# A change to a kernel

A Trainium2 kernel in raw Bass. Each change is traced through the code before it is run; then its result is given, and at the end why.

## The inputs

From the reference program:

~~~python
kernel_name = 'mk_decoder_postln_d1_seqx_r4_370b8a'
~~~

The reference program's inputs, by name, type and shape:

~~~text
x: float32 [2, 512, 1024]
ctx_4096: float32 [2, 1024, 1024]
L0_attn_w_q: float32 [1024, 4096]
L0_attn_w_k: float32 [1024, 1024]
L0_attn_w_v: float32 [1024, 1024]
L0_attn_w_o: float32 [4096, 1024]
L0_attn_w_lq: float32 [1024, 256]
L0_attn_w_lk: float32 [256, 4096]
L0_attn_w_lv: float32 [1024, 4096]
L0_attn_w_lo: float32 [4096, 1024]
L0_xattn_x1_scale: float32 [1]
L0_xattn_x1_zp: float32 [1]
L0_xattn_x2_scale: float32 [1]
L0_xattn_x2_zp: float32 [1]
L0_ffn_weight: float32 [1024, 1024]
~~~

## The kernel

This version passes the check below. Parts that the changes do not touch are left out, as marked.

~~~python
from contextlib import ExitStack
import numpy as np
import concourse.bass as bass
from concourse import mybir
ALU = mybir.AluOpType
ACT = mybir.ActivationFunctionType
F32 = mybir.dt.float32
F32R = mybir.dt.float32r
BF16 = mybir.dt.bfloat16
RMAX = bass.bass_isa.ReduceOp.max
P = 128
B, S, D = 2, 512, 1024
H, KVH, HD = 32, 8, 128
HG = H // KVH
LAT = 256
SC = 1024
FFN = 1024
KT = D // P
TT = S // P
N = 512
EPS = 1e-5
THETA = 10000.0
SCALE = 1.0 / float(np.sqrt(HD))
MASKED = -3.0e38
QMIN, QMAX = 0.0, 255.0
ROUND = 1.5 * 2.0 ** 23
FP8_MAX, ABS_EPS = 448.0, 1e-12
C_LK, C_KV, C_Q, C_LV, C_PREV, C_OWN, CHUNKS = 0, 2, 6, 14, 22, 30, 38
C_LQ = 4
C_TAIL = 8
PER_BATCH = C_LQ + KVH * CHUNKS + C_TAIL
RAW, SPLIT = 4, 6
AHEAD = 4
RAW_SLOT = [c % 4 if c < 32 else (c - 32) % 3 for c in range(CHUNKS)]
SPLIT_SLOT = [c % 6 if c < 18 else (c - 18) % 5 for c in range(CHUNKS)]
LQ_POS, TAIL_POS = 8, 0
FIRST_PARTS = [(0, 1), (2, 3), (4, 5), (6,), (7,), (8,), (), (9,), (), (10,), (), (11,), (12,), (13,), (14,), (15,)]
NEXT_PARTS = [(0,), (1,), (2, 3), (4,), (5, 6), (7, 8), (), (9,), (), (10,), (), (11,), (12,), (13,), (14,), (15,)]
CROSS_PARTS = {1: (0, 0), 2: (0, 1), 3: (1, 0), 4: (1, 1)}
UNITS = 8
ROPES = 2 * HG + 1
TRI = [(3, 0, 0, 512), (2, 1, 512, 384), (0, 1, 896, 128), (1, 2, 1024, 256)]
PT = [(0, 0, 0, 512), (1, 1, 512, 384), (3, 1, 896, 128), (2, 2, 1024, 256)]
SPW = 1280
PT_BANKS = [(0, 0, 512), (1, 512, 512), (2, 1024, 256)]
def positions():
    one = [LQ_POS + c for c in range(C_LQ)] + list(range(CHUNKS)) * KVH + [TAIL_POS + c for c in range(C_TAIL)]
    return one * B
def distances(slots):
    last, out = {}, []
    for n, p in enumerate(positions()):
        s = slots[p]
        out.append(n - last[s] if s in last else 0)
        last[s] = n
    return out
def nth_use():
    count, out = {}, []
    for p in positions():
        s = RAW_SLOT[p]
        count[s] = count.get(s, 0) + 1
        out.append(count[s])
    return out
RAW_BACK, SPLIT_BACK, RAW_USE = distances(RAW_SLOT), distances(SPLIT_SLOT), nth_use()
RAW_PER_GROUP = [RAW_SLOT.count(s) for s in range(RAW)]
def chunk(b, g, c):
    return b * PER_BATCH + C_LQ + g * CHUNKS + c
def program(nc, wstream, xt, x, ctxt, wf, cos, sin, mask, ident, quant, out):
    ctx = ExitStack()
    with ctx:
        def sem(name):
            return ctx.enter_context(nc.semaphore(name))
        r_dram = nc.dram_tensor("r_scratch", (2, P, TT, N), F32, kind="Internal").ap()
        q2_dram = nc.dram_tensor("q2_scratch", (2 * B * KT, P, N), BF16, kind="Internal").ap()
        wf_hi_dram, wf_lo_dram = (nc.dram_tensor(n, (2 * KT, P, N), F32, kind="Internal").ap()
                                  for n in ("wf_hi_scratch", "wf_lo_scratch"))
        NT = B * TT
        def sb(name, shape, dt, stack=ctx):
            return stack.enter_context(nc.sbuf_tensor(name, shape, dt))
# ... lines 79 to 97 left out
            v_hi, v_lo = (sb(n, [P, TT, HD], F32R, mem) for n in ("v_hi", "v_lo"))
# ... lines 99 to 108 left out
        def at(kb, name, shape, dt):
            with ExitStack() as mem:
                if kb:
                    sb(f"ahead_of_{name}", [P, 256 * kb], F32, mem)
                return sb(name, shape, dt, mem)
# ... lines 114 to 116 left out
        wf_hi, wf_lo = at(0, "wf_hi", [P, KT, FFN], F32R), at(32, "wf_lo", [P, KT, FFN], F32R)
# ... lines 118 to 125 left out
        def tile(i):
            return xs[:, i] if i < TT else acc[:, i - TT]
        def product_of(t):
            return parked_0[:] if t == 0 else parked[:, t - 1]
        IS1, IS2, Z1, Z2, RZ1, RZ2, D1, D2, S12, KD, ND1, ND2 = range(12)
        XS, WS, INV, C1, C2, C3, EPS_AT, W_PART, W_RUN, W_ALL, X_PART, X_ALL, NRZ1 = range(12, 25)
        def col(c):
            return sc[:, c:c + 1]
# ... lines 134 to 138 left out
        BANK_A = [ctx.enter_context(nc.psum_tensor(f"bank_a{i}", [P, N], F32)) for i in range(4)]
        BANK_B = [ctx.enter_context(nc.psum_tensor(f"bank_b{i}", [P, N], F32)) for i in range(4)]
# ... lines 141 to 168 left out
        pT_hi_done, pT_lo_done = sem("pT_hi_done"), sem("pT_lo_done")
        o_ready, o_hi_done, o_lo_done = sem("o_ready"), sem("o_hi_done"), sem("o_lo_done")
        part_ready = sem("part_ready")
        added = sem("added")
# ... lines 173 to 185 left out
        wf_out, wf_hi_in, wf_lo_in = sem("wf_out"), sem("wf_hi_in"), sem("wf_lo_in")
# ... lines 187 to 208 left out
        def wait(eng, s, value):
            if not isinstance(value, int) or value > 0:
                eng.wait_ge(s, value)
        def bank_done(s, G, t, used):
            return (s, 3 * G + t + 1) if t < 3 else (chunk_used, used)
        def load_x(eng, b, quarter):
            if quarter >= 2:
                eng.wait_ge(x_lo_done, 4 * b + quarter - 1)
            eng.dma_start(x_raw[quarter % 2], xt[b, :, 1024 * quarter:1024 * (quarter + 1)])\
               .then_inc(x_in[quarter % 2], 16)
        block = ctx.enter_context(nc.Block())
        @block.sync
        def _(sp):
            def load(b, g, c, pos, n):
                slot = RAW_SLOT[pos]
                if RAW_BACK[n]:
                    sp.wait_ge(lo_done, chunk(b, g, c) - RAW_BACK[n] + 1)
                row = chunk(0, g, c)
                sp.dma_start(w_raw[:, slot], wstream[row]).then_inc(raw_in[slot], 16)
            def store_split(m):
                sp.wait_ge(piece_lo_done, m + 1)
                sp.sem_inc(piece_turn, 1)
                sp.dma_start(wf_hi_dram[m], piece_hi[:].bitcast(F32)).then_inc(wf_out, 16)
                sp.dma_start(wf_lo_dram[m], stage_w[:]).then_inc(wf_out, 16)
            def load_wf(b, g, j):
                G = g + KVH * b
                if b == 0:
                    wait(sp, w_part_done, 2 * G + j)
                elif j or not isinstance(g, int) or g:
                    sp.wait_ge(wf_out, 64 * g + 32 * j)
                else:
                    sp.wait_ge(w_part_done, 2 * KVH)
                sp.sem_inc(piece_turn, 1)
                sp.dma_start(stage_w[:], wf[2 * g + j]).then_inc(wf_in, 16)
            def pieces(b, g, c):
                G = g + KVH * b
                if c == 0 and b and not (isinstance(g, int) and g == 0):
                    store_split(2 * g - 1)
                if c == 1:
                    wait(sp, q2_done, 2 * G)
                    sp.sem_inc(piece_turn, 1)
                    sp.dma_start(stage[:], ctxt[2 * G]).then_inc(stage_in, 16)
                if c == 4:
                    load_wf(b, g, 0)
                if c in (14, 30):
                    j = (14, 30).index(c)
                    sp.wait_ge(q2_done, 2 * G + j + 1)
                    sp.sem_inc(piece_turn, 1)
                    sp.dma_start(q2_dram[2 * G + j], stage_q[:]).then_inc(q2_out, 16)
                    if j == 0:
                        sp.dma_start(stage[:], ctxt[2 * G + 1]).then_inc(stage_in, 16)
                if c == 22 and b:
                    store_split(2 * g)
                if c == 25:
                    load_wf(b, g, 1)
            def load_split(to, of, k, s):
                sp.dma_start(to[:, k].bitcast(F32).rearrange("p (h n) -> p h n", h=2),
                             of[2 * k:2 * k + 2].rearrange("h p n -> p h n")).then_inc(s, 16)
            sp.dma_start(qv[:], quant).then_inc(qv_in, 16)
            for quarter in range(4):
                load_x(sp, 0, quarter)
                load(0, 0, quarter - C_LQ, LQ_POS + quarter, chunk(0, 0, quarter - C_LQ))
            for b in range(B):
                last = KVH - 1 if b == B - 1 else KVH
                for c in range(CHUNKS):
                    load(b, 0, c, c, chunk(b, 0, c))
                    if b == 0 and c == 1:
                        for table, src in ((cos_sb, cos), (sin_sb, sin), (ident_sb, ident), (mask_sb, mask)):
                            sp.dma_start(table[:], src).then_inc(consts_in, 16)
                    if b == 0 and c == 16:
                        sp.dma_start(acc[:].rearrange("p t n -> p (t n)"), x[0]).then_inc(acc_in, 16)
                    pieces(b, 0, c)
                with sp.Fori(1, last) as g:
                    for c in range(CHUNKS):
                        load(b, g, c, c, chunk(b, 1, c))
                        pieces(b, g, c)
                if b + 1 < B:
                    for c in range(C_TAIL):
                        load(b, KVH, c, TAIL_POS + c, chunk(b, KVH, c))
                    for c in range(C_LQ):
                        load(b + 1, 0, c - C_LQ, LQ_POS + c, chunk(b + 1, 0, c - C_LQ))
            b = B - 1
            for c in range(CHUNKS):
                load(b, KVH - 1, c, c, chunk(b, 1, c))
                pieces(b, KVH - 1, c)
                if c == C_OWN:
                    sp.wait_ge(chunk_used, chunk(b, KVH - 1, C_PREV))
                    sp.wait_ge(wf_out, 32 * (2 * KT - 2))
                    for k in range(KT - 1):
                        load_split(wf_hi, wf_hi_dram, k, wf_hi_in)
            for c in range(C_TAIL // 2):
                load(b, KVH, c, TAIL_POS + c, chunk(b, KVH, c))
            store_split(2 * KT - 1)
            sp.wait_ge(scores_ready, 4 * UNITS * KVH * B)
            for h in range(2):
                sp.dma_start(xs[:, :, N * h:N * (h + 1)], r_dram[h]).then_inc(xs_in, 16)
            sp.wait_ge(wf_out, 32 * 2 * KT)
            load_split(wf_hi, wf_hi_dram, KT - 1, wf_hi_in)
            for c in range(C_TAIL // 2, C_TAIL):
                load(b, KVH, c, TAIL_POS + c, chunk(b, KVH, c))
                for k in (2 * c - C_TAIL, 2 * c - C_TAIL + 1):
                    load_split(wf_lo, wf_lo_dram, k, wf_lo_in)
            sp.wait_ge(chunk_used, B * PER_BATCH)
            sp.wait_ge(q2_out, 16 * 2 * KVH * B)
            for n in range(KT // 2):
                sp.dma_start(q2[:, 2 * n:2 * n + 2].rearrange("p a (h n) -> p (a h) n", h=2),
                             q2_dram[2 * KT * b + 4 * n:2 * KT * b + 4 * n + 4].rearrange("h p n -> p h n")
                             ).then_inc(q2_in, 16)
            for i in range(NT):
                sp.wait_ge(y_done, i + 1)
                sp.dma_start(out[i // TT, i % TT], tile(i)).then_inc(y_out, 16)
            sp.wait_ge(y_out, 16 * NT)
        @block.gpsimd
        def _(pool):
            def low(b, g, c, pos):
                pool.wait_ge(hi_done, chunk(b, g, c) + 1)
                r, s = RAW_SLOT[pos], SPLIT_SLOT[pos]
                nc.gpsimd.tensor_tensor(w_lo[:, s], w_raw[:, r], w_hi[:, s].bitcast(F32),
                                        ALU.subtract).then_inc(lo_done, 1)
            def add_columns(b, G, j):
                pool.wait_ge(q2_done, 2 * G + j + 1)
                pool.wait_ge(cols_added, 2 * G + j + b + 1)
                nc.gpsimd.tensor_tensor(col_part[:, j], col_part[:, j], stage_q[:], ALU.add).then_inc(cols_added, 1)
            def piece_low(m):
                pool.wait_ge(piece_hi_done, m + 1)
                nc.gpsimd.tensor_tensor(stage_w[:].bitcast(F32R), stage_w[:], piece_hi[:].bitcast(F32),
                                        ALU.subtract).then_inc(piece_lo_done, 1)
            def add_corr(i, corr):
                pool.wait_ge(sums_added, i + 1)
                pool.wait_ge(corr_done, 2 * (i // TT) + 2)
                nc.gpsimd.tensor_tensor(acc[:, i % TT], acc[:, i % TT], corr[:], ALU.add).then_inc(corr_added, 1)
            def group(b, g, first):
                G = g + KVH * b
                for c in range(CHUNKS):
                    low(b, g, c, c)
                    if c == 6 and first and b:
                        pool.wait_ge(w_run_done, 2 * KVH)
                        nc.gpsimd.partition_all_reduce(col(W_ALL), col(W_RUN), P, RMAX).then_inc(w_all, 1)
                    if c == 12 and first:
                        wait(pool, colsum_ready, 2 * b)
                        nc.gpsimd.memset(col_part[:], 0.0).then_inc(cols_added, 1)
                    if c in (16, 28):
                        add_columns(b, G, (16, 28).index(c))
                    if b and first and C_PREV <= c < C_PREV + TT:
                        add_corr(c - C_PREV, corr0)
                    if b and c in (17, 33):
                        piece_low(2 * g + (17, 33).index(c))
            for b in range(B):
                for c in range(C_LQ):
                    low(b, 0, c - C_LQ, LQ_POS + c)
                group(b, 0, True)
                with pool.Fori(1, KVH) as g:
                    group(b, g, False)
                for c in range(C_TAIL):
                    low(b, KVH, c, TAIL_POS + c)
            for t in range(TT):
                add_corr(TT + t, corr1)
            pool.wait_ge(x_max, 1)
            nc.gpsimd.partition_all_reduce(col(X_ALL), col(X_PART), P, RMAX).then_inc(x_all, 1)
        @block.scalar
        def _(act):
            def high(b, g, c, pos, n):
                r, s = RAW_SLOT[pos], SPLIT_SLOT[pos]
                steps = g - n[0]
                act.wait_ge(raw_in[r], 16 * (RAW_USE[n[1]] + steps * RAW_PER_GROUP[r]))
                if SPLIT_BACK[n[1]]:
                    act.wait_ge(chunk_used, chunk(b, g, c) - SPLIT_BACK[n[1]] + 1)
                nc.scalar.activation(w_hi[:, s], w_raw[:, r], ACT.Copy).then_inc(hi_done, 1)
            def high_ahead(b, g, c, table_g):
# ... lines 378 to 398 left out
            def rotated_high(G, i, hi):
                act.wait_ge(rope_sum, ROPES * G + i + 1)
                nc.scalar.activation(hi, rope_a[i % 2], ACT.Copy).then_inc(rope_hi, 1)
            def exponentials(G, u):
                for i, (_, _, at, w) in enumerate(TRI):
                    act.wait_ge(masked, 4 * (UNITS * G + u) + i + 1)
                    part = probs[:, u % 2, at:at + w]
                    nc.scalar.activation(part, part, ACT.Exp, bias=row_min[:, u % 2, i:i + 1], scale=-1.0,
                                         accum_out=row_sum[:, u % 2, i:i + 1]).then_inc(exped, 1)
            def pT_high(G, u):
                for i, (bank, at, w) in enumerate(PT_BANKS):
                    act.wait_ge(pT_ready, 3 * (UNITS * G + u) + i + 1)
                    nc.scalar.activation(pT_hi[:, at:at + w], BANK_B[bank][:, 0:w], ACT.Copy).then_inc(pT_hi_done, 1)
            def o_high(G, u):
                act.wait_ge(o_ready, UNITS * G + u + 1)
                nc.scalar.activation(o_hi[:, u], BANK_B[3][:], ACT.Copy).then_inc(o_hi_done, 1)
            def root_of_x1(b, t):
                n = TT * b + t
                act.wait_ge(ln_moments, n + 1)
                act.wait_ge(scalars, 1)
                nc.scalar.activation(spread[:, n:n + 1], moments[:, n, 1:2], ACT.Sqrt,
                                     bias=col(EPS_AT)).then_inc(ln_root, 1)
            def shift_piece(G, j):
                act.wait_ge(stage_in, 16 * (2 * G + j + 1))
                act.wait_ge(scalars, 1)
                nc.scalar.activation(stage[:], stage[:], ACT.Identity, bias=qv[:, 3:4],
                                     scale=col(IS2)).then_inc(affine, 1)
            def piece_high(m):
                act.wait_ge(w_clipped, m + 1)
                wait(act, wf_out, 32 * m)
                nc.scalar.activation(piece_hi[:], stage_w[:], ACT.Copy).then_inc(piece_hi_done, 1)
# ... lines 430 to 453 left out
            def copy_q1T(i):
                act.wait_ge(q1T_ready, i + 1)
                bank = BANK_A[i] if i < TT else BANK_B[i % 2]
                to = q1T[:, i] if i < TT else q1T_1[:, i % 2]
                if i >= TT + 2:
                    act.wait_ge(cross_ready, 2 * TT + 2 * (i - TT - 1))
                nc.scalar.activation(to, bank[:].bitcast(BF16), ACT.Copy).then_inc(q1T_done, 1)
            def load_q2_0():
                act.wait_ge(chunk_used, PER_BATCH)
                act.wait_ge(q2_out, 16 * 2 * KVH)
                for h in range(2):
                    of = q2_dram[0:2 * KT].rearrange("(k h) p n -> h p k n", h=2)
                    act.dma_start(q2_0[h][:], of[h]).then_inc(q2_0_in[h], 16)
            def store_r(h):
                act.wait_ge(r_stats, TT * (h + 1))
                act.dma_start(r_dram[h], acc[:, :, N * h:N * (h + 1)]).then_inc(r_out, 16)
            def load_acc(h):
                act.wait_ge(r_out, 16 * (h + 1))
                of = x[1].rearrange("p (t n) -> p t n", t=TT)
                act.dma_start(acc[:, :, N * h:N * (h + 1)], of[:, :, N * h:N * (h + 1)]).then_inc(acc_in, 16)
            def crossed(c):
                if c == 3:
                    load_q2_0()
                if c in (12, 13):
                    shift_x1(c - 12)
                if c in (14, 15):
                    centre_q1(c - 14)
                    shift_x1(c - 12)
                if c in (16, 17):
                    centre_q1(c - 14)
                    add_sums(2 * (c - 16))
                    add_sums(2 * (c - 16) + 1)
                if c == C_PREV:
                    for t in range(TT):
                        copy_q1T(t)
                if c in (28, 30):
                    load_acc((28, 30).index(c))
                if c in (26, 28):
                    store_r((26, 28).index(c))
            def group(b, g, tg):
                G = g + KVH * b
                for c in range(CHUNKS):
                    high_ahead(b, g, c, tg)
                    if c == 1 and tg:
                        o_high(G - 1, UNITS - 1)
                    if 2 <= c < 6:
                        rotated_high(G, c - 2, lk_hi[:, c - 2])
                    if c == 6:
                        act.wait_ge(chunk_used, chunk(b, g, C_Q))
                        nc.scalar.activation(v_raw, BANK_B[1][:], ACT.Copy).then_inc(v_copied, 1)
                    if c == 7:
                        rotated_high(G, 4, k_hi[:])
                    if c == 9:
                        act.wait_ge(vT_ready, G + 1)
                        nc.scalar.activation(v_hi[:].rearrange("p t n -> p (t n)"), BANK_B[2][:],
                                             ACT.Copy).then_inc(v_hi_done, 1)
                    if c in (8, 19):
                        shift_piece(G, (8, 19).index(c))
                    if b and not tg and c < C_PREV:
                        crossed(c)
                    if 15 <= c < 19:
                        rotated_high(G, c - 10, q_hi[:, c - 15])
                    if c == C_PREV:
                        for t in range(TT):
                            act.wait_ge(*bank_done(lv_ready, G, t, chunk(b, g, C_PREV)))
                            nc.scalar.activation(lv_hi[:, t], BANK_B[t][:], ACT.Copy).then_inc(lv_hi_done, 1)
                        if b and not tg:
                            crossed(c)
                            act.wait_ge(corr_added, TT)
                        exponentials(G, 0)
                    if c == C_PREV + 1:
                        exponentials(G, 1)
                    if c > C_PREV + 1:
                        u = (c - C_PREV - 2) // 2
                        if c % 2 == 0:
                            pT_high(G, u)
                        else:
                            o_high(G, u)
                            exponentials(G, u + 2) if u + 2 < UNITS else None
                        if b and not tg:
                            crossed(c)
                    if b and c in (12, 29):
                        piece_high(2 * g + (12, 29).index(c))
                pT_high(G, UNITS - 1)
            for b in range(B):
                if b == 0:
                    for quarter in range(4):
                        split_x(0, quarter)
                        high(0, 0, quarter - C_LQ, LQ_POS + quarter, (0, chunk(0, 0, quarter - C_LQ)))
                for c in range(C_LQ):
                    high(b, 0, c, c, (0, chunk(b, 0, c)))
                if b:
                    for t in range(TT):
                        root_of_x1(b - 1, t)
                for l in range(2):
                    act.wait_ge(*((chunk_used, chunk(b, 0, 0)) if l else (lq_ready, b + 1)))
                    nc.scalar.activation(lq_hi[:, l], BANK_A[l][:], ACT.Copy).then_inc(lq_hi_done, 1)
                group(b, 0, 0)
                with act.Fori(1, KVH) as g:
                    group(b, g, 1)
                o_high(KVH * (b + 1) - 1, UNITS - 1)
                if b + 1 < B:
                    for c in range(C_TAIL):
                        high_ahead(b, KVH, c, KVH)
                        if c in (0, 2, 4, 6):
                            split_x(b + 1, c // 2)
            def root(i, n):
                act.wait_ge(moments_ready, n + 1)
                nc.scalar.activation(spread[:, i:i + 1], moments[:, i, 1:2], ACT.Sqrt,
                                     bias=col(EPS_AT)).then_inc(roots_ready, 1)
            def apply_layernorm(i):
                act.wait_ge(shifts_ready, i + 1)
                if i == 0:
                    act.wait_ge(xs_in, 32)
                nc.scalar.activation(tile(i), tile(i), ACT.Identity, bias=shift[:, i:i + 1],
                                     scale=spread[:, i:i + 1]).then_inc(x2_done, 1)
            def x2T_high(i):
                for half in range(2):
                    act.wait_ge(x2T_ready, 2 * i + half + 1)
                    nc.scalar.activation(x2T_hi[i // TT][:, i % TT, N * half:N * (half + 1)],
                                         BANK_B[2 * (i % 2) + half][:], ACT.Copy).then_inc(x2T_hi_done, 1)
            def park(t):
                act.wait_ge(ffn_ready, 2 * t + 2)
                for half in range(2):
                    nc.scalar.activation(product_of(t)[:, N * half:N * (half + 1)],
                                         BANK_A[2 * (t % 2) + half][:], ACT.Copy).then_inc(ffn_parked, 1)
            b = B - 1
            high_ahead(b, KVH, 0, KVH)
            for i in range(TT):
                root(i, i)
            high_ahead(b, KVH, 1, KVH)
            high_ahead(b, KVH, 2, KVH)
            apply_layernorm(0)
            high_ahead(b, KVH, 3, KVH)
            apply_layernorm(1)
            x2T_high(0)
            x2T_high(1)
            apply_layernorm(2)
            apply_layernorm(3)
            x2T_high(2)
            x2T_high(3)
            for t in range(TT):
                root_of_x1(b, t)
            shift_x1(TT)
            shift_x1(TT + 1)
            centre_q1(TT)
            add_sums(TT)
            shift_x1(TT + 2)
            park(0)
            copy_q1T(TT)
            centre_q1(TT + 1)
            add_sums(TT + 1)
            shift_x1(TT + 3)
# ... lines 607 to 635 left out
        def _(dve):
# ... lines 637 to 646 left out
            def rotated_low(G, i, hi, lo):
                dve.wait_ge(rope_hi, ROPES * G + i + 1)
                nc.vector.tensor_tensor(lo, rope_a[i % 2], hi.bitcast(F32), ALU.subtract).then_inc(rope_lo, 1)
            def mask_scores(G, u):
                for i, (_, bank, at, w) in enumerate(TRI):
                    col = at - N * bank
                    dve.wait_ge(scores_ready, 4 * (UNITS * G + u) + (1, 3, 3, 4)[i])
                    dve.sem_inc(scores_seen, 1)
                    nc.vector.tensor_tensor_reduce(
                        out=probs[:, u % 2, at:at + w], in0=BANK_B[bank][:, col:col + w],
                        in1=mask_sb[:, N - w:N], scale=-SCALE, scalar=3.4e38, op0=ALU.add, op1=ALU.min,
                        accum_out=row_min[:, u % 2, i:i + 1]).then_inc(masked, 1)
            def normalise(G, u):
# ... lines 660 to 662 left out
                for i, (_, _, at, w) in enumerate(TRI):
                    part = probs[:, u % 2, at:at + w]
                    nc.vector.tensor_scalar(part, part, row_inv[:, u % 2, i:i + 1], None,
                                            ALU.mult).then_inc(normed, 1)
            def pT_low(G, u):
                for i, (bank, at, w) in enumerate(PT_BANKS):
                    dve.wait_ge(pT_hi_done, 3 * (UNITS * G + u) + i + 1)
                    nc.vector.tensor_tensor(pT_lo[:, at:at + w], BANK_B[bank][:, 0:w],
                                            pT_hi[:, at:at + w].bitcast(F32), ALU.subtract).then_inc(pT_lo_done, 1)
            def o_low(G, u):
                dve.wait_ge(o_hi_done, UNITS * G + u + 1)
                nc.vector.tensor_tensor(o_lo[:, u], BANK_B[3][:], o_hi[:, u].bitcast(F32),
                                        ALU.subtract).then_inc(o_lo_done, 1)
            def add_part(b, p, half, used, first):
                if first:
                    dve.wait_ge(acc_in, 16 * (b + 1 + (half if b else 0)))
                for t in range(TT):
                    dve.wait_ge(*bank_done(part_ready, p, t, used))
                    if not first:
                        dve.wait_ge(added, 4 * (p - 2) + t + 1)
                    where = acc[:, t, N * half:N * (half + 1)]
                    nc.vector.tensor_tensor(where, BANK_A[t][:], where, ALU.add).then_inc(added, 1)
# ... lines 685 to 701 left out
            def clip_weights(g, j):
                m = 2 * g + j
                dve.wait_ge(wf_in, 16 * (2 * KVH + m + 1))
                nc.vector.tensor_scalar(stage_w[:], stage_w[:], col(WS), FP8_MAX, ALU.mult, ALU.min).then_inc(w_scaled, 1)
                dve.wait_ge(w_scaled, m + 1)
                nc.vector.tensor_scalar(stage_w[:], stage_w[:], -FP8_MAX, None, ALU.max).then_inc(w_clipped, 1)
            def round_x1(i):
                at_i = (q1f_0 if i < TT else q1f)[:, i % 2]
                dve.wait_ge(q1_shifted, i + 1)
                nc.vector.tensor_scalar(at_i, at_i, QMAX, ROUND, ALU.min, ALU.add).then_inc(q1_rounded, 1)
# ... lines 712 to 718 left out
            def half_stats_of_r(t, half):
                dve.wait_ge(cross_summed, TT * half + t + 1)
                nc.vector.bn_stats(stats[:, t, half], acc[:, t, N * half:N * (half + 1)]).then_inc(r_stats, 1)
            def half_stats_of_x1(b, t, half):
                n = TT * b + t
                dve.wait_ge(added, 4 * (4 * KVH * (b + 1) - 2 + half) + t + 1)
                nc.vector.bn_stats(stats[:, n, half], acc[:, t, N * half:N * (half + 1)]).then_inc(ln_stats, 1)
            def moments_of_x1(b, t):
                n = TT * b + t
                half_stats_of_x1(b, t, 1)
                dve.wait_ge(ln_stats, 2 * TT * b + TT + t + 1)
                nc.vector.bn_aggr(moments[:, n], stats[:, n].rearrange("p a n -> p (a n)")).then_inc(ln_moments, 1)
            def layernorm_of_x1(b, t):
                n = TT * b + t
                dve.wait_ge(ln_root, n + 1)
                nc.vector.reciprocal(spread[:, n:n + 1], spread[:, n:n + 1]).then_inc(ln_inv, 1)
                dve.wait_ge(ln_inv, n + 1)
                nc.vector.tensor_scalar(acc[:, t], acc[:, t], moments[:, n, 0:1], spread[:, n:n + 1],
                                        ALU.subtract, ALU.mult).then_inc(ln_done, 1)
            def weight_piece(b, g, j):
                if b == 0:
                    largest_weight(g, j)
                else:
                    clip_weights(g, j)
            def group(b, g, first):
                G = g + KVH * b
                p = 4 * KVH * b + 4 * g - 2
                tiles = [(BANK_A[h], bank_done(lk_ready, G, h, chunk(b, g, C_KV)), lk_hi[:, h], lk_lo[:, h]) for h in range(HG)]
                tiles += [(BANK_B[0], (kv_ready, G + 1), k_hi[:], k_lo[:])]
                tiles += [(BANK_A[h], bank_done(q_ready, G, h, chunk(b, g, C_LV)), q_hi[:, h], q_lo[:, h]) for h in range(HG)]
                for i in range(ROPES):
                    bank, ready, hi, lo = tiles[i]
                    rotate(G, i, bank, ready)
                    if i == 1 and not first:
                        o_low(G - 1, UNITS - 1)
                    if i not in (0, HG + 1):
                        rotated_low(G, i - 1, *tiles[i - 1][2:])
                    if i == HG:
                        rotated_low(G, i, hi, lo)
                        dve.wait_ge(v_hi_done, G + 1)
                        nc.vector.tensor_tensor(v_lo[:].rearrange("p t n -> p (t n)"), BANK_B[2][:],
                                                v_hi[:].bitcast(F32).rearrange("p t n -> p (t n)"),
                                                ALU.subtract).then_inc(v_lo_done, 1)
                        quantise_piece(b, G, 0)
                        if first and b:
                            dve.wait_ge(w_all, 1)
                            fp8_scale(WS, col(W_ALL))
                        weight_piece(b, g, 0)
                    if i == HG and first and b:
                        layernorm_of_x1(b - 1, 2)
                        layernorm_of_x1(b - 1, 3)
                        round_x1(0)
                        round_x1(1)
                    if i == HG + 1 and first and b:
                        round_x1(2)
                        round_x1(3)
                rotated_low(G, ROPES - 1, *tiles[-1][2:])
                for t in range(TT):
                    dve.wait_ge(lv_hi_done, TT * G + t + 1)
                    nc.vector.tensor_tensor(lv_lo[:, t], BANK_B[t][:], lv_hi[:, t].bitcast(F32),
                                            ALU.subtract).then_inc(lv_lo_done, 1)
                mask_scores(G, 0)
                normalise(G, 0)
                mask_scores(G, 1)
                quantise_piece(b, G, 1)
                for u in range(UNITS):
                    if u < 2 and first and b:
                        for t in range(TT):
                            cross_residual(t, u)
                    pT_low(G, u)
                    if u + 1 < UNITS:
                        normalise(G, u + 1)
                    if u in (0, 2) and not first:
                        add_part(b, p + u // 2, u // 2, chunk(b, g, C_PREV + 4 + 2 * u), False)
                    if u in (4, 6):
                        add_part(b, p + u // 2, u // 2 - 2, chunk(b, g, C_PREV + 4 + 2 * u), first)
                    if u + 1 < UNITS:
                        o_low(G, u)
                    if u + 2 < UNITS:
                        mask_scores(G, u + 2)
                    if u < 2 and first and b:
                        for t in range(TT):
                            half_stats_of_r(t, u)
                    if u == 1:
                        weight_piece(b, g, 1)
            def x_low(b, quarter):
                dve.wait_ge(x_hi_done, 4 * b + quarter + 1)
                k = slice(2 * quarter, 2 * quarter + 2)
                nc.vector.tensor_tensor(xT_lo[:, k].rearrange("p k n -> p (k n)"), x_raw[quarter % 2],
                                        xT_hi[:, k].bitcast(F32).rearrange("p k n -> p (k n)"),
                                        ALU.subtract).then_inc(x_lo_done, 1)
            steps = [0]
            def link(ins):
                steps[0] += 1
                ins.then_inc(dve_step, 1)
                dve.wait_ge(dve_step, steps[0])
            def fp8_scale(c, biggest):
                link(nc.vector.tensor_scalar(col(c), biggest, ABS_EPS, None, ALU.max))
                link(nc.vector.reciprocal(col(c), col(c)))
                link(nc.vector.tensor_scalar(col(c), col(c), FP8_MAX, None, ALU.mult))
            def correct(b, half):
                corr = corr1 if b else corr0
                dve.wait_ge(colsum_ready, 2 * b + half + 1)
                nc.vector.tensor_scalar(corr[:, N * half:N * (half + 1)], BANK_B[2 + half][:], col(C1), col(C2),
                                        ALU.mult, ALU.add).then_inc(corr_done, 1)
            s1, z1, s2, z2 = (qv[:, c:c + 1] for c in range(4))
            for b in range(B):
                if b == 0:
                    for quarter in range(4):
                        x_low(0, quarter)
                    dve.wait_ge(qv_in, 16)
                    link(nc.vector.memset(col(EPS_AT), EPS))
                    link(nc.vector.memset(col(W_RUN), 0.0))
                    link(nc.vector.reciprocal(col(IS1), s1))
                    link(nc.vector.reciprocal(col(IS2), s2))
                    for z, zc, rz, d, nd in ((z1, Z1, RZ1, D1, ND1), (z2, Z2, RZ2, D2, ND2)):
                        link(nc.vector.tensor_scalar(col(zc), z, QMIN, QMAX, ALU.max, ALU.min))
                        link(nc.vector.tensor_scalar(col(rz), col(zc), ROUND, None, ALU.add))
                        link(nc.vector.tensor_scalar(col(zc), col(rz), ROUND, None, ALU.subtract))
                        link(nc.vector.tensor_tensor(col(d), z, col(zc), ALU.subtract))
                        link(nc.vector.tensor_scalar(col(nd), col(d), -1.0, None, ALU.mult))
                    link(nc.vector.tensor_scalar(col(NRZ1), col(RZ1), -1.0, None, ALU.mult))
                    link(nc.vector.tensor_tensor(col(S12), s1, s2, ALU.mult))
                    link(nc.vector.tensor_tensor(col(KD), col(D1), col(D2), ALU.mult))
                    link(nc.vector.tensor_scalar(col(KD), col(KD), float(SC), None, ALU.mult))
                    link(nc.vector.tensor_tensor(col(C1), col(ND1), col(S12), ALU.mult))
                    link(nc.vector.tensor_tensor(col(C2), col(KD), col(S12), ALU.mult))
                    nc.vector.tensor_tensor(col(C3), col(ND2), col(S12), ALU.mult).then_inc(scalars, 1)
                    dve.wait_ge(scalars, 1)
                for l in range(2):
                    dve.wait_ge(lq_hi_done, 2 * b + l + 1)
                    nc.vector.tensor_tensor(lq_lo[:, l], BANK_A[l][:], lq_hi[:, l].bitcast(F32),
                                            ALU.subtract).then_inc(lq_lo_done, 1)
                if b == 0:
                    dve.wait_ge(consts_in, 64)
                    link(nc.vector.memset(ones[:], 1.0))
                    nc.vector.tensor_copy(ident_b[:], ident_sb[:]).then_inc(tables, 1)
                if b:
                    correct(0, 0)
                    correct(0, 1)
                    layernorm_of_x1(0, 0)
                    layernorm_of_x1(0, 1)
                group(b, 0, True)
                with dve.Fori(1, KVH) as g:
                    group(b, g, False)
                o_low(KVH * (b + 1) - 1, UNITS - 1)
                if b + 1 < B:
                    p = 4 * KVH * (b + 1) - 2
                    add_part(b, p, 0, chunk(b, KVH, 4), False)
                    x_low(b + 1, 0)
                    x_low(b + 1, 1)
                    for t in range(TT):
                        half_stats_of_x1(b, t, 0)
                    x_low(b + 1, 2)
# ... lines 873 to 876 left out
            def moments_of(i, n):
                for half in range(2):
                    link(nc.vector.bn_stats(stats[:, i, half], tile(i)[:, N * half:N * (half + 1)]))
                nc.vector.bn_aggr(moments[:, i], stats[:, i].rearrange("p a n -> p (a n)")).then_inc(moments_ready, 1)
            def layernorm(i, n, done):
                dve.wait_ge(roots_ready, n + 1)
                link(nc.vector.reciprocal(spread[:, i:i + 1], spread[:, i:i + 1]))
                nc.vector.tensor_scalar(tile(i), tile(i), moments[:, i, 0:1], spread[:, i:i + 1],
                                        ALU.subtract, ALU.mult).then_inc(done, 1)
            def shift_of(i):
                dve.wait_ge(roots_ready, i + 1)
                link(nc.vector.reciprocal(spread[:, i:i + 1], spread[:, i:i + 1]))
                nc.vector.tensor_scalar(shift[:, i:i + 1], moments[:, i, 0:1], spread[:, i:i + 1], -1.0,
                                        ALU.mult, ALU.mult).then_inc(shifts_ready, 1)
            def largest_x2(i):
                dve.wait_ge(x2_done, i + 1)
                link(nc.vector.tensor_reduce(row_abs[:, i:i + 1], tile(i), mybir.AxisListType.X, ALU.max,
                                             apply_absolute_value=True))
# ... lines 895 to 911 left out
            def finish_parked(t):
                dve.wait_ge(ffn_parked, 2 * t + 2)
                link(nc.vector.scalar_tensor_tensor(out=tile(t), in0=product_of(t), scalar=col(INV), in1=tile(t),
                                                    op0=ALU.mult, op1=ALU.add))
                moments_of(t, NT + t)
# ... lines 917 to 989 left out
        def _(pe):
            def product(dst, still, move, start, stop):
                nc.tensor.matmul(dst, still[0], move[0], start=start, stop=False)
                nc.tensor.matmul(dst, still[0], move[1], start=False, stop=False)
                return nc.tensor.matmul(dst, still[1], move[0], start=False, stop=stop)
            def weights(pos, a, z):
                s = SPLIT_SLOT[pos]
                return w_hi[:, s, a:z], w_lo[:, s, a:z]
            def xk(k, a=0, z=S):
                return xT_hi[:, k, a:z], xT_lo[:, k, a:z]
            def scores(G, u):
                h = 2 * (u // 4) + u % 2
                if u == 0:
                    pe.wait_ge(rope_lo, ROPES * G + ROPES)
                elif u == 1:
                    pe.wait_ge(masked, 4 * (UNITS * G + 1))
                else:
                    pe.wait_ge(pT_lo_done, 3 * (UNITS * G + u - 1))
                for i, (qt, bank, at, w) in enumerate(TRI):
                    q = q_hi[:, h, P * qt:P * qt + P], q_lo[:, h, P * qt:P * qt + P]
                    if u % 4 < 2:
                        k = k_hi[:, 0:w], k_lo[:, 0:w]
                    else:
                        k = lk_hi[:, h, 0:w], lk_lo[:, h, 0:w]
                    col = at - N * bank
                    if u == 0 and i != 2:
                        pe.wait_ge(lv_lo_done, TT * G + bank + 1)
                    product(BANK_B[bank][:, col:col + w], q, k, True, True).then_inc(scores_ready, 1)
            def transposes(G, u):
                if u + 1 < UNITS:
                    pe.wait_ge(masked, 4 * (UNITS * G + u + 2))
                else:
                    pe.wait_ge(pT_lo_done, 3 * (UNITS * G + u))
                pe.wait_ge(normed, 4 * (UNITS * G + u + 1))
                row = {qt: at for qt, _, at, _ in TRI}
                for kt, bank, at, _ in PT:
                    for qt in range(kt, TT):
                        src, dst = row[qt] + P * kt, at - N * bank + P * (qt - kt)
                        last = nc.tensor.transpose(BANK_B[bank][:, dst:dst + P], probs[:, u % 2, src:src + P],
                                                   ident_sb[:])
                    if kt != 1:
                        last.then_inc(pT_ready, 1)
            def values(G, u):
                h = 2 * (u // 4) + u % 2
                pe.wait_ge(pT_lo_done, 3 * (UNITS * G + u + 1))
                if u == 0:
                    pe.wait_ge(v_lo_done, G + 1)
                    pe.wait_ge(lv_lo_done, TT * G + TT)
                else:
                    pe.wait_ge(o_lo_done, UNITS * G + u)
                for kt, _, at, w in sorted(PT):
                    if u % 4 < 2:
                        v = v_hi[:, kt], v_lo[:, kt]
                    else:
                        v = lv_hi[:, kt, HD * h:HD * (h + 1)], lv_lo[:, kt, HD * h:HD * (h + 1)]
                    p = pT_hi[:, at:at + w], pT_lo[:, at:at + w]
                    last = product(BANK_B[3][:, P * kt:N], v, p, kt == 0, kt == TT - 1)
                last.then_inc(o_ready, 1)
            def split(b, g, c):
                pe.wait_ge(lo_done, chunk(b, g, c) + 1)
            def output(b, g, c, pos, i, p, base, free):
                half, u = i // 4, i % 4
                split(b, g, c)
                for t in range(TT):
                    if u == 0:
                        pe.wait_ge(*(free(t) if half == 0 else (added, 4 * p + t + 1)))
                    o = o_hi[:, base + u, P * t:P * (t + 1)], o_lo[:, base + u, P * t:P * (t + 1)]
                    last = product(BANK_A[t][:], o, weights(pos, 0, N), u == 0, u == 3)
                    if t == TT - 1:
                        last.then_inc(chunk_used, 1)
                    elif u == 3:
                        last.then_inc(part_ready, 1)
            def skip(b, g, c):
                split(b, g, c)
                nc.tensor.drain().then_inc(chunk_used, 1)
            def column_sums(b):
                pe.wait_ge(cols_added, (2 * KVH + 1) * (b + 1))
                for half in range(2):
                    nc.tensor.matmul(BANK_B[2 + half][:], ones[:], col_part[:, half], start=True,
                                     stop=True).then_inc(colsum_ready, 1)
# ... lines 1070 to 1090 left out
            def group(b, g, first):
                G = g + KVH * b
# ... lines 1093 to 1104 left out
                if not first:
                    values(G - 1, UNITS - 1)
                if not (first and b == 0):
                    pe.wait_ge(pT_lo_done, 3 * UNITS * G)
# ... lines 1109 to 1112 left out
                        for i in range(2):
                            w = weights(C_KV + c, at + HD * i, at + HD * (i + 1))
                            last = product(BANK_B[i][:], w, xk(k), k == 0, k == KT - 1)
                            if k == KT - 1 and i == 0:
                                last.then_inc(kv_ready, 1)
                    last.then_inc(chunk_used, 1)
                for k in range(KT):
                    split(b, g, C_Q + k)
                    for h in range(HG):
                        if k == 0:
                            pe.wait_ge(rope_read, ROPES * G + h + 1)
                        last = product(BANK_A[h][:], weights(C_Q + k, HD * h, HD * (h + 1)), xk(k),
                                       k == 0, k == KT - 1)
                        if h == HG - 1:
                            last.then_inc(chunk_used, 1)
                        elif k == KT - 1:
                            last.then_inc(q_ready, 1)
                    if k == 2:
                        pe.wait_ge(v_copied, G + 1)
                        if b == 0 and first:
                            pe.wait_ge(consts_in, 64)
                        if b and first:
                            pe.wait_ge(corr_done, 2)
                        for t in range(TT):
                            last = nc.tensor.transpose(BANK_B[2][:, P * t:P * (t + 1)], v_raw[:, P * t:P * (t + 1)],
                                                       ident_sb[:])
                        last.then_inc(vT_ready, 1)
                for k in range(KT):
                    split(b, g, C_LV + k)
                    for t in range(TT):
                        if k == 0:
                            held = ((rope_read, ROPES * G + HG + 1), (v_copied, G + 1), (v_lo_done, G + 1),
                                    (o_lo_done, UNITS * G))[t]
                            wait(pe, *held)
                        last = product(BANK_B[t][:], xk(k, P * t, P * (t + 1)), weights(C_LV + k, 0, N),
                                       k == 0, k == KT - 1)
                        if t == TT - 1:
                            last.then_inc(chunk_used, 1)
                        elif k == KT - 1:
                            last.then_inc(lv_ready, 1)
                def queries_out(t):
                    return rope_read, ROPES * G + HG + 1 + t + 1
                def prev(i):
                    if first:
                        return skip(b, g, C_PREV + i)
                    if i == 0:
                        pe.wait_ge(o_lo_done, UNITS * G)
                    output(b, g, C_PREV + i, C_PREV + i, i, p, 4, queries_out)
                def own(i):
                    if i < 4:
                        pe.wait_ge(o_lo_done, UNITS * G + i + 1)
                    free = queries_out if first else (lambda t: (added, 4 * (p + 1) + t + 1))
                    if first and b:
                        free = lambda t: (cross_summed, TT + t + 1)
                    output(b, g, C_OWN + i, C_OWN + i, i, p + 2, 0, free)
                def part(slot):
                    if first and b and slot == 0:
                        for t in range(TT):
                            pe.wait_ge(*queries_out(t))
                            transpose_q1(t)
                    if first and b and slot in CROSS_PARTS:
                        early_cross(*CROSS_PARTS[slot])
                    for i in ((NEXT_PARTS if b else FIRST_PARTS)[slot] if first else (slot,)):
                        prev(i) if i < 8 else own(i - 8)
                part(0)
                scores(G, 0)
                part(1)
                scores(G, 1)
                for u in range(UNITS):
                    if u < UNITS - 1:
                        part(2 * u + 2)
                    transposes(G, u)
                    if u < UNITS - 1:
                        part(2 * u + 3)
                        values(G, u)
                    if u + 2 < UNITS:
                        scores(G, u + 2)
            def last_output(b, i):
                p = 4 * KVH * (b + 1) - 2
                output(b, KVH, i, TAIL_POS + i, i, p, 4, lambda t: (added, 4 * (p - 1) + t + 1))
            for b in range(B):
                for c in range(C_LQ):
                    split(b, 0, c - C_LQ)
                    for k in (2 * c, 2 * c + 1):
                        if k % 2 == 0:
                            pe.wait_ge(x_lo_done, 4 * b + k // 2 + 1)
                        for l in range(2):
                            if k == 0 and b:
                                pe.wait_ge(added, 4 * (4 * KVH * b - 1) + l + 1)
                            at = LAT * (k % 2) + P * l
                            last = product(BANK_A[l][:], weights(LQ_POS + c, at, at + P), xk(k),
                                           k == 0, k == KT - 1)
                            if k == KT - 1 and l == 0:
                                last.then_inc(lq_ready, 1)
                    last.then_inc(chunk_used, 1)
                pe.wait_ge(lq_lo_done, 2 * (b + 1))
                if b:
                    pe.wait_ge(added, 4 * 4 * KVH * b)
                    pe.wait_ge(pT_lo_done, 3 * UNITS * KVH * b)
                    pe.wait_ge(tables, 1)
                    column_sums(0)
                group(b, 0, True)
                with pe.Fori(1, KVH) as g:
                    group(b, g, False)
                for i in range(C_TAIL // 2):
                    if i == 2:
                        values(KVH * (b + 1) - 1, UNITS - 1)
                    if i in (0, 3):
                        pe.wait_ge(o_lo_done, UNITS * KVH * (b + 1) - (0 if i else 1))
                    last_output(b, i)
                if b + 1 < B:
                    for i in range(C_TAIL // 2, C_TAIL):
                        last_output(b, i)
            def transpose_x2(i):
                pe.wait_ge(x2_done, i + 1)
                for half in range(2):
                    if i >= 2:
                        pe.wait_ge(x2T_lo_done, 2 * (i - 2) + half + 1)
                    for k in range(4):
                        last = nc.tensor.transpose(BANK_B[2 * (i % 2) + half][:, P * k:P * (k + 1)],
                                                   tile(i)[:, P * (4 * half + k):P * (4 * half + k + 1)],
                                                   ident_sb[:])
                    last.then_inc(x2T_ready, 1)
            def cross_product(t):
                i = TT + t
                pe.wait_ge(q1T_done, i + 1)
                if t == 0:
                    pe.wait_ge(q2_in, 16 * (KT // 2))
                    pe.wait_ge(corr_done, 4)
                for half in range(2):
                    if t:
                        pe.wait_ge(cross_summed, 2 * (i - 1) + half + 1)
                    for k in range(KT):
                        last = nc.tensor.matmul(BANK_B[2 + half][:], q1T_1[:, i % 2, P * k:P * (k + 1)],
                                                q2[:, k, N * half:N * (half + 1)], start=k == 0, stop=k == KT - 1)
                    last.then_inc(cross_ready, 1)
            def ffn(i, half):
                pe.wait_ge(x2T_lo_done, 2 * (i + 1))
                if i == 0 and half == 0:
                    pe.wait_ge(wf_hi_in, 16 * KT)
                    pe.wait_ge(wf_lo_in, 16 * KT)
                if i < 2:
                    pe.wait_ge(added, 4 * (4 * KVH * B - 1) + 2 * i + half + 1)
                elif i < TT + 2:
                    pe.wait_ge(ffn_parked, 2 * (i - 2) + half + 1)
                else:
                    pe.wait_ge(ffn_read, 2 * (i - 2 - TT) + half + 1)
                part = slice(N * half, N * (half + 1))
                for k in range(KT):
                    x2 = tuple(x[i // TT][:, i % TT, P * k:P * (k + 1)] for x in (x2T_hi, x2T_lo))
                    last = product(BANK_A[2 * (i % 2) + half][:], x2, (wf_hi[:, k, part], wf_lo[:, k, part]),
                                   k == 0, k == KT - 1)
# ... lines 1265 to 1304 left out
_OUT = (B, S, D)
def kernel(x, ctx_4096, L0_attn_w_q, L0_attn_w_k, L0_attn_w_v, L0_attn_w_o, L0_attn_w_lq, L0_attn_w_lk,
# ... lines 1307 to 1310 left out
    def rows(w, c):
        return np.asarray(w).reshape(-1, P, w.shape[1] // c, c)
# ... lines 1313 to 1315 left out
    def pair(g, j):
        heads = [HG * g + 2 * j, HG * g + 2 * j + 1]
        return [w[h, :, half] for half in range(2) for w in (wo, wlo) for h in heads]
# ... lines 1319 to 1337 left out
    def halves(w):
        return np.asarray(w).reshape(-1, P, 2, N).transpose(0, 2, 1, 3).reshape(-1, P, N)
# ... lines 1340 to 1346 left out
    for name, a in arrays.items():
        arrays[name] = np.ascontiguousarray(a)
        args[name] = nc.dram_tensor(name, a.shape, mybir.dt.from_np(a.dtype), kind="ExternalInput").ap()
    out = nc.dram_tensor("out", (B, TT, P, D), F32, kind="ExternalOutput").ap()
# ... lines 1351 to 1355 left out
~~~

## The check

Each version is built for the chip and then run in the instruction-level simulator with its race detector on. The run must end, and the outputs must be finite and agree with the reference within bounds. A version can fail by a data race, a semaphore race, a deadlock, NaN or inf, wrong values, a read of memory that it has not written, or a refusal by the build. The simulator fills memory that was never written with NaN and refuses most reads of bytes that still belong to an earlier tile.

## Change 1, to the kernel above

~~~diff
--- before.py
+++ after.py
@@ -528,8 +528,8 @@
                         if c % 2 == 0:
                             pT_high(G, u)
                         else:
+                            exponentials(G, u + 2) if u + 2 < UNITS else None
                             o_high(G, u)
-                            exponentials(G, u + 2) if u + 2 < UNITS else None
                         if b and not tg:
                             crossed(c)
                     if b and c in (12, 29):
@@ -792,10 +792,10 @@
                         add_part(b, p + u // 2, u // 2, chunk(b, g, C_PREV + 4 + 2 * u), False)
                     if u in (4, 6):
                         add_part(b, p + u // 2, u // 2 - 2, chunk(b, g, C_PREV + 4 + 2 * u), first)
+                    if u + 2 < UNITS:
+                        mask_scores(G, u + 2)
                     if u + 1 < UNITS:
                         o_low(G, u)
-                    if u + 2 < UNITS:
-                        mask_scores(G, u + 2)
                     if u < 2 and first and b:
                         for t in range(TT):
                             half_stats_of_r(t, u)
@@ -1184,9 +1184,10 @@
                     transposes(G, u)
                     if u < UNITS - 1:
                         part(2 * u + 3)
-                        values(G, u)
                     if u + 2 < UNITS:
                         scores(G, u + 2)
+                    if u < UNITS - 1:
+                        values(G, u)
             def last_output(b, i):
                 p = 4 * KVH * (b + 1) - 2
                 output(b, KVH, i, TAIL_POS + i, i, p, 4, lambda t: (added, 4 * (p - 1) + t + 1))
~~~

### Trace

1. The hunks.
- Hunk 1 (ACT, odd c > C_PREV+1): `exponentials(G, u + 2)` now precedes `o_high(G, u)`. Touches probs[:, u%2], row_min, row_sum, masked, exped, BANK_B[3], o_hi, o_ready, o_hi_done.
- Hunk 2 (DVE): `mask_scores(G, u + 2)` now precedes `o_low(G, u)`. Touches BANK_B[0..2], mask_sb, probs, row_min, scores_ready, scores_seen, masked, BANK_B[3], o_hi, o_hi_done, o_lo, o_lo_done.
- Hunk 3 (PE): `scores(G, u + 2)` now precedes `values(G, u)`. Touches BANK_B[0..3], pT_hi, pT_lo, pT_lo_done, o_ready.
No operand, shape or count changes.

2. New orders per trip u.
- PE: part(2u+2), transposes(u), part(2u+3), scores(u+2), values(u).
- DVE: pT_low(u), normalise(u+1), add_part, mask_scores(u+2), o_low(u).
- ACT: c=24+2u pT_high(u); c=25+2u exponentials(u+2), o_high(u).

3. Does scores(u+2) overwrite BANK_B[0..2] while pT is still read out? It waits `pT_lo_done >= 3 * (UNITS * G + u - 1)` with argument u+2, so 3(8G+u+1): 3 for G=0, u=0; 18 for u=5. That is values(u)'s own count. pT_low(u) waits pT_hi_done first, so both readers have finished.

4. Cycle in the attention chain? scores(u+2) needs pT_low(u); mask_scores(u+2) needs scores(u+2); exponentials(u+2) needs masked; values(u) needs pT_low(u) and `o_lo_done >= 8G+u`, that is o_low(u-1), from the previous DVE trip. o_high(u) needs values(u), o_low(u) needs o_high(u). transposes(u+1) needs masked for u+2 and normed for u+1, both earlier on DVE than o_low(u). Every edge points backwards.

5. The output parts. `own(i)` for i<4 waits `o_lo_done >= 8G+i+1`. Non-first groups: slot s=8+i. own(0) is slot 8 = part(2·3+2), needing o_low(0); own(3) is slot 11, trip 4, needing o_low(3), which needs values(3), issued in trip 3. First groups: own(0)=8 sits in slot 5 (trip 1), own(1) in slot 7 (trip 2), own(2) in slot 9 (trip 3), own(3) in slot 11 (trip 4). Each needs values(u-1) or earlier, already issued.

6. add_part before mask_scores on DVE: u=0 needs chunk_used ≥ chunk(26), prev(3), slot 3 = part(2·0+3), before scores(2). u=2: chunk 30, slot 7. u=4: chunk 34, slot 11. u=6: chunk 38, slot 15, and no scores follow. PE waits on `added`: prev(4) is half 1 and wants add_part of u=0 only if `4*p+t+1` covers it; it sits in slot 4, trip 1, after DVE's trip 0 add_part. No wait reaches forward.

7. The weight stream: `high_ahead` is left out; ACT's highs at step c come before the moved calls and keep their position. The swap only matters if exponentials(u+2) now blocks a high that PE needs before scores(u+2). Previously ACT also ran exponentials(u+2) within step 25+2u, before step 26+2u, so the set of highs issued before it is the same. PE now needs less, not more, before scores(u+2); o_high(u) needs values(u), with no `split` between the two.

8. probs[:, u%2]: mask_scores(u+2) overwrites what transposes(u) read. DVE's pT_low(u) waited pT_hi_done ← pT_ready from those transposes, and scores_ready for u+2 comes from later matmuls; the Trainium skill (TensorE: Matmul & The Clock Gate) states matmuls finish in program order. row_min slot: exponentials(u) read it, before normalise(u) and transposes(u). row_sum slot: exponentials(u+2) waits masked, downstream of normed(u). normalise's first lines are left out.

9. pT_hi and pT_lo: values(u) reads them; pT_high(u+1) rewrites after pT_ready from transposes(u+1), issued after values(u). pT_low(u+1) follows pT_hi_done. Ordered.

10. BANK_B[3]: values(u) start clears bank 3 only; scores use banks 0–2 with `True, True`. values(u) waits o_low(u-1), which waited o_high(u-1). While values(u) writes bank 3, DVE reads banks 0–2: different banks.

11. Lost transitive orders. Formerly masked(u+2) implied o_low(u) had issued, and scores(u+2) followed values(u)'s waits. values(0) waited v_lo_done and `lv_lo_done >= 4G+4`; does scores(2), reading lk and writing banks 0–2, need them? pT_low(0) follows all lv_lo and v_lo on DVE, and scores(0) already waited lv_lo_done per bank and rope_lo. transposes(u+1) touches no bank 3. ACT against DVE in PSUM: o_high reads bank 3, mask_scores banks 0–2; pT_high(u+1) follows transposes(u+1), which waits masked(u+2). o_hi[:, u] rewrite: readers prev(i) of slots ≤7 read o[4..7]; o_high(4) follows values(4), trip 4. Semaphore increments stay one source each, in the same sequence.

12. First group of b=1: cross_residual(t,u) precedes pT_low(u), early_cross in slots 1–4; slot 3, 4 unaffected. half_stats_of_r now follows o_low(u), still within trip u; store_r(0) at c=26 follows o_high(0) at c=25, and store_r(1) at c=28 follows o_high(1) at c=27. early_cross and cross_residual are partly left out.

13. No cycle or unordered access appears. The riskiest new access is scores(u+2) writing BANK_B[0..2] ahead of values(u), closed by `pe.wait_ge(pT_lo_done, 3 * (UNITS * G + u - 1))`. The version should pass.

Verdict before the run: it passes the check (chance of passing: 88 in 100).

### Result

The version failed with a data race.

~~~text
RaceCondition: Single-core race (core 0)
WRITE(wf_lo) without proper synchronization with prior op READ(v_hi) which is PE instruction #11732, but this WRITE is only synchronized with PE instructions through #11730. The current op is SDMA packets on HWDGE queue of SP (qSPDynamicHW) engines 0,1,2,3,4,5,6,7,8,9,10,11,12,13,14,15 (#781 on engine 0).
Prior Instruction I-10552 :  PE Matmult out=[dt.float32@bank_b3_set:[[512, 128], [1, 512]]] in=[dt.float32r@pT_lo_set:[[1280, 128], [1, 512]], dt.float32r@v_hi_set:[[512, 128], [1, 128]]] start_tensor_calc=False stop_tensor_calc=False tile_size=(128, 128) tile_position=(0, 0) 
Current Instruction I-1219 :  SP DMACopy out=[dt.float32@wf_lo_set+3072:[[8192, 128], [512, 2], [1, 512]]] in=[dt.float32@wf_lo_scratch_set+393216:[[512, 128], [65536, 2], [1, 512]]] queue=qSPDynamicHW mode=Copy oob_is_err=True cce_op=AluOpType.bypass single_packet=False ant_dge_precooked=True  update:S[wf_lo_in]+=16
~~~

## Trying a fix

The SP DMA writes `wf_lo` at offset 3072, which is k = 3, from `load_split(wf_lo, wf_lo_dram, k, wf_lo_in)`. The bytes are those of `v_hi`, still read by PE #11732, the second matmul of a `values` call; SP is ordered only through #11730. SP's guard is `sp.wait_ge(scores_ready, 4 * UNITS * KVH * B)`, count 512, reached by scores(15, 7). `values` reads `v_hi` for u % 4 < 2, last at u = 5. Hunk 3 put scores(G, 7) ahead of values(G, 5) in that trip, so the count no longer covers this reader. SP must wait for values(15, 5), whose `o_ready` count is 8·15 + 6 = 126. Waiting beside the old guard, before the `xs` loads, keeps the new PE order and restores the old cover for every load that follows.

~~~diff
--- before.py
+++ after.py
@@ -301,4 +301,5 @@
             store_split(2 * KT - 1)
             sp.wait_ge(scores_ready, 4 * UNITS * KVH * B)
+            sp.wait_ge(o_ready, UNITS * KVH * B - 2)
             for h in range(2):
                 sp.dma_start(xs[:, :, N * h:N * (h + 1)], r_dram[h]).then_inc(xs_in, 16)
~~~

An `o_ready` of 126 comes from the last matmul of values(15, 5), after every `v_hi` and `v_lo` read and after scores(15, 7), so the later loads into `xs`, `wf_hi` and `wf_lo` are ordered. The new risk is a deadlock: values(15, 5) needs chunks of its group and, through ACT's `high_ahead`, the first tail chunk, all loaded before this wait, so none is expected. Another reuse of memory in left-out lines could still have leaned on the old order. Chance of passing: 90 in 100.

The patched version passed the check.

The pass confirms that SP lacked order after values(15, 5); the patched version was not run on a chip. The patch cures the fault and keeps all three hunks. It gives up only the start of the `xs` loads, and of what follows, before values(15, 5) ends. The message names only `wf_lo`, so the wait may come earlier than needed. The run tested the hunks together, so none is proven alone.

## Why change 1 failed

Of the raising engine's own work, a count on a semaphore covers only what the engine finished before it raised that count. The Trainium skill (TensorE: Matmul & The Clock Gate) states that matmuls complete in program order. Before the change values(15, 5) stood ahead of scores(15, 7), so SP's wait on `scores_ready` covered its reads of `v_hi` without naming them.

The Trainium skill (Trainium Architecture — The Big Picture) calls unsynchronised access to the same memory a real hazard: on a chip the DMA could overwrite V before the matmul reads it (not run).

The trace in hindsight. No step visited the SP program. Step 11, "Lost transitive orders", looked at PE, DVE and ACT and closed with "Semaphore increments stay one source each, in the same sequence." That holds per semaphore, but it does not show that each count still implies the same finished work.

Listing every printed wait on `scores_ready` finds SP's wait ahead of the `xs` and `wf_lo` loads. The helper `at(...)` and the `mem` stack on `v_hi, v_lo` suggest that later buffers overlay earlier ones. The exact overlap is left out, but the lost order in front of those loads was printed.

Step 1 omitted `v_hi`, `v_lo` and `lv_hi`, `lv_lo` from what hunk 3 touches. It also omitted `scores_ready`, the semaphore whose counts the moved `scores` call raises. Step 13 picked the wrong riskiest access. Step 13's "No cycle or unordered access appears" is false: SP's write of `wf_lo` was unordered against a read in values(15, 5).

To carry over. When two calls on one engine swap places, list every wait, on all queues including the DMA issuers, on the semaphore of the call that moved earlier, and check what each wait relied on having finished. Look first at end-of-loop loads into SBUF that reuse bytes of buffers read by the call that moved later.
